# A change to a kernel

A Trainium2 kernel in Tile. Each change is traced through the code before it is run; then its result is given, and at the end why.

## The inputs

The reference program's inputs, by name, type and shape:

~~~text
L0_attn_x: float32 [16, 512, 128]
L0_attn_qkv_w: float32 [384, 128]
L0_attn_qkv_b: float32 [384]
L0_attn_proj_w: float32 [128, 128]
L0_attn_proj_b: float32 [128]
L0_ffn_router_w: float32 [160, 128]
L0_ffn_expert_bias: float32 [160]
L0_ffn_w_gate: float32 [160, 64, 128]
L0_ffn_w_down: float32 [160, 128, 64]
L0_ffn_w_gate_shared: float32 [64, 128]
L0_ffn_w_down_shared: float32 [128, 64]
L0_c: float32 [16, 128]
L0_wmod: float32 [128, 768]
~~~

## The kernel

This version passes the check below. Parts that the changes do not touch are left out, as marked.

~~~python
from contextlib import ExitStack
from itertools import chain
from types import SimpleNamespace
import concourse.bass as bass
import concourse.tile as tile
from concourse import mybir
# ... lines 7 to 12 stand in the diff
PSUM = bass.MemoryType.PSUM
SA, CA, GA, SB, CB, GB = range(6)
NB = 16
S = 512
D = 128
P = 128
NBLK = S // P
H = 16
HD = 8
HP = 32
NG = H * HP // P
# ... lines 24 to 32 stand in the diff
SCALE = HD ** -0.5
OFF = [sum(S - P * a for a in range(i)) for i in range(NBLK + 1)]
@with_exitstack
# ... lines 36 to 43 stand in the diff
    def load_x(eng, b):
        eng.dma_start(
            out=x[:, b * NBLK : (b + 1) * NBLK, :],
            in_=t["x"][b].rearrange("(n p) d -> p n d", p=P),
# ... lines 48 to 74 stand in the diff
    eps = const.tile([P, 1], FP, tag="eps", name="eps")
    nc.vector.memset(eps, EPS)
    mod = const.tile([D, 6, NB], FP, tag="mod", name="mod")
    with tc.tile_pool(name="pmod", bufs=1, space=PSUM) as pp, tc.tile_pool(
        name="smod", bufs=1
    ) as sp:
        sc = sp.tile([D, NB], FP)
        nc.scalar.activation(sc, cT, AF.Silu)
        pm = pp.tile([D, 6, NB], FP)
        for k in range(6):
            nc.tensor.matmul(
                pm[:, k, :], lhsT=wmod[:, k * D : (k + 1) * D], rhs=sc, start=True, stop=True
            )
        nc.vector.tensor_copy(mod, pm)
        for k in (CA, CB):
            nc.vector.tensor_scalar(mod[:, k, :], mod[:, k, :], 1.0, None, ALU.add)
        for k in (GA, GB):
            g = mod[:, k, :]
            sign = sp.tile([D, NB], FP)
            nc.vector.tensor_scalar(sign, g, 0.0, 2.0, ALU.is_ge, ALU.mult)
            nc.vector.tensor_scalar(sign, sign, 1.0, None, ALU.subtract)
            mag = sp.tile([D, NB], FP)
            nc.vector.tensor_scalar(mag, g, -1.0, None, ALU.mult)
            nc.vector.tensor_tensor(mag, mag, g, ALU.max)
            nc.vector.tensor_scalar(mag, mag, 0.25, None, ALU.max)
# ... lines 100 to 106 stand in the diff
        nc.vector.bn_aggr(stat[:, n, :], six)
    def invert(stat, sl):
        nc.scalar.activation(stat[:, sl, 1], stat[:, sl, 1], AF.Sqrt, bias=eps)
        nc.vector.reciprocal(stat[:, sl, 1], stat[:, sl, 1])
    def normalized(pool, stat, n):
        xn = pool.tile([P, D], FP, tag="xn", name="xn", bufs=4)
        nc.vector.tensor_scalar(
            xn, x[:, n, :], stat[:, n, 0:1], stat[:, n, 1:2], ALU.subtract, ALU.mult
        )
        return xn
    def first_statistics(blocks):
        for n in range(blocks.start, blocks.stop):
            moments(stat1, n)
# ... lines 120 to 127 stand in the diff
def attention(tc, c, x, mod, statistics, normalization):
    nc = tc.nc
    stat1, stat2 = statistics
    first_statistics, moments, normalized = normalization
    with ExitStack() as ctx:
        sb = ctx.enter_context(tc.tile_pool(name="attn", bufs=2))
        pads = ctx.enter_context(tc.tile_pool(name="pads", bufs=1))
        ps = ctx.enter_context(tc.tile_pool(name="attn_ps", bufs=1, space=PSUM))
        def bank2():
            return ps.tile([P, 2, S], FP, tag="s", name="s", bufs=3)
        kpad = pads.tile([P, NBLK, H, HP], FP, tag="kpad", name="kpad")
        qpads = [
            pads.tile([P, NBLK, H, HP], FP, tag=f"qpad{i}", name=f"qpad{i}") for i in range(2)
        ]
        vpads = [
            pads.tile([P, NBLK, H, HP], FP, tag=f"vpad{i}", name=f"vpad{i}") for i in range(2)
        ]
        for n, pad in enumerate((kpad, qpads[0], vpads[0], qpads[1], vpads[1])):
            (nc.gpsimd if n % 2 else nc.vector).memset(pad, 0.0)
        for pad in (kpad, *vpads):
            nc.gpsimd.memset(pad[:, :, :, HD : HD + 1], 1.0)
        def masked(sc, mask):
            nc.vector.tensor_tensor(sc, sc, mask.unsqueeze(1).broadcast_to([P, 2, P]), ALU.add)
        kTs, qTs = {}, {}
        def prepare(b):
            n0 = b * NBLK
            xns = [normalized(sb, stat1, n0 + j) for j in range(NBLK)]
            yield
            pt = bank2()
            for j in range(NBLK):
                nc.tensor.transpose(pt[:, 0, j * P : (j + 1) * P], xns[j], c.ident)
            hT = sb.tile([D, S], FP, tag="hT", name="hT")
            nc.vector.tensor_scalar(
                hT, pt[:, 0, :], mod[:, CA, b : b + 1], mod[:, SA, b : b + 1], ALU.mult, ALU.add
            )
            yield
            qpad, v = qpads[b % 2], vpads[b % 2]
            for half in range(2):
                js = slice(2 * half, 2 * half + 2)
                pq = bank2()
                for jj in range(2):
                    j = 2 * half + jj
                    nc.tensor.matmul(
                        pq[:, jj, 0 : 3 * D],
                        lhsT=hT[:, j * P : (j + 1) * P],
                        rhs=c.wqkv,
                        start=True,
                        stop=True,
                    )
                qk = sb.tile([P, 2, 2 * H, HD], FP, tag="qk", name="qk")
                nc.vector.tensor_tensor(
                    qk.rearrange("p j h d -> p j (h d)"),
                    pq[:, :, 0 : 2 * D],
                    c.bqkv[:, 0 : 2 * D].unsqueeze(1).broadcast_to([P, 2, 2 * D]),
                    ALU.add,
                )
                nc.vector.tensor_tensor(
                    v[:, js, :, 0:HD],
                    pq[:, :, 2 * D : 3 * D].rearrange("p j (h d) -> p j h d", d=HD),
                    c.bqkv[:, 2 * D : 3 * D]
                    .rearrange("p (h d) -> p h d", d=HD)
                    .unsqueeze(1)
                    .broadcast_to([P, 2, H, HD]),
                    ALU.add,
                )
                yield
                ra = sb.tile([P, 2, 2 * H, HD], FP, tag="ra", name="ra", bufs=1)
                rb = sb.tile([P, 2, 2 * H, HD], FP, tag="rb", name="rb", bufs=1)
                nc.gpsimd.tensor_tensor(
                    ra, qk, c.cos[:, js, :].unsqueeze(2).broadcast_to([P, 2, 2 * H, HD]), ALU.mult
                )
                lo, hi = slice(0, HD // 2), slice(HD // 2, HD)
                for to, of in ((lo, hi), (hi, lo)):
                    nc.vector.tensor_tensor(
                        rb[:, :, :, to],
                        qk[:, :, :, of],
                        c.sin[:, js, to].unsqueeze(2).broadcast_to([P, 2, 2 * H, HD // 2]),
                        ALU.mult,
                    )
                nc.vector.tensor_tensor(
                    qpad[:, js, :, 0:HD], ra[:, :, 0:H, :], rb[:, :, 0:H, :], ALU.add
                )
                nc.gpsimd.tensor_tensor(
                    kpad[:, js, :, 0:HD], ra[:, :, H:, :], rb[:, :, H:, :], ALU.add
                )
                yield
            for g in range(NG):
                kT = kTs[b, g] = sb.tile([P, S], FP, tag="kT", name="kT", bufs=6)
                qT = qTs[b, g] = sb.tile([P, S], FP, tag="qT", name="qT", bufs=5)
                pt = bank2()
                for side, pad in ((0, kpad), (1, qpad)):
                    for j in range(NBLK):
                        nc.tensor.transpose(
                            pt[:, side, j * P : (j + 1) * P],
                            pad[:, j, 4 * g : 4 * g + 4, :].rearrange("p h d -> p (h d)"),
                            c.ident,
                        )
                nc.scalar.copy(kT, pt[:, 0, :])
                nc.vector.tensor_copy(qT, pt[:, 1, :])
                yield
        def maxima(b, g):
            kT, qT, qpad = kTs[b, g], qTs[b, g], qpads[b % 2]
            for j in range(NBLK):
                n = P * (j + 1)
                for pr in range(2):
                    sc = bank2()
                    for a in range(2):
                        r = HP * (2 * pr + a)
                        nc.tensor.matmul(
                            sc[:, a, 0:n],
                            lhsT=qT[r : r + HD, j * P : (j + 1) * P],
                            rhs=kT[r : r + HD, 0:n],
# ... lines 240 to 242 left out
                    masked(sc[:, :, n - P : n], c.mask_q)
                    h = 4 * g + 2 * pr
                    nc.vector.tensor_reduce(
                        qpad[:, j, h : h + 2, HD], sc[:, :, 0:n], AX.X, ALU.max, negate=True
                    )
        def shifted(b, g):
            pt = bank2()
            for j in range(NBLK):
                nc.tensor.transpose(
                    pt[:, 0, j * P : (j + 1) * P],
                    qpads[b % 2][:, j, 4 * g : 4 * g + 4, :].rearrange("p h d -> p (h d)"),
                    c.ident,
                )
            qm = sb.tile([P, S], FP, tag="qm", name="qm")
            nc.scalar.copy(qm, pt[:, 0, :])
            return qm
        def exponentials(b, g, pr, qm):
            kT = kTs[b, g]
            pT = sb.tile([P, 2, OFF[NBLK]], FP, tag="pT", name="pT")
            for i in range(NBLK):
                n = S - P * i
                sc = bank2()
                for a in range(2):
                    r = HP * (2 * pr + a)
                    nc.tensor.matmul(
                        sc[:, a, 0:n],
                        lhsT=kT[r : r + HD + 1, i * P : (i + 1) * P],
                        rhs=qm[r : r + HD + 1, i * P : S],
# ... lines 271 to 273 left out
                masked(sc[:, :, 0:P], c.mask_k)
                nc.scalar.activation(
                    pT[:, :, OFF[i] : OFF[i] + n], sc[:, :, 0:n], AF.Exp, scale=SCALE
                )
            return pT
        def weighted(b, g, pr, pT, av):
            v = vpads[b % 2]
            for i in range(NBLK):
                for a in range(2):
                    r = 2 * pr + a
                    nc.tensor.matmul(
                        av[HP * r : HP * (r + 1), i * P : S],
                        lhsT=v[:, i, 4 * g + r, :],
                        rhs=pT[:, a, OFF[i] : OFF[i + 1]],
                        start=(i == 0),
                        stop=(i == NBLK - 1),
                    )
        def collect(g, av, att):
            avs = sb.tile([P, S], FP, tag="avs", name="avs")
            nc.scalar.copy(avs, av)
            yield
            pt = bank2()
            for j in range(NBLK):
                nc.tensor.transpose(
                    pt[:, 0, j * P : (j + 1) * P], avs[:, j * P : (j + 1) * P], c.ident
                )
            wide = pt[:, 0, :].rearrange("p (j h d) -> p j h d", j=NBLK, d=HP)
            rs = sb.tile([P, NBLK, P // HP], FP, tag="rs", name="rs")
            nc.vector.reciprocal(rs, wide[:, :, :, HD])
            n = HD * P // HP
            nc.vector.tensor_tensor(
                att[:, :, g * n : (g + 1) * n].rearrange("p j (h d) -> p j h d", d=HD),
                wide[:, :, :, 0:HD],
                rs.unsqueeze(3).broadcast_to([P, NBLK, P // HP, HD]),
                ALU.mult,
            )
            yield
        def project(b, att):
            n0 = b * NBLK
            pt = bank2()
            for j in range(NBLK):
                nc.tensor.transpose(pt[:, 0, j * P : (j + 1) * P], att[:, j, :], c.ident)
            aT = sb.tile([D, S], FP, tag="aT", name="aT")
            nc.scalar.copy(aT, pt[:, 0, :])
            yield
            py = bank2()
            nc.tensor.matmul(py[:, 0, :], lhsT=c.wproj, rhs=aT, start=True, stop=True)
            yT = sb.tile([D, S], FP, tag="yT", name="yT")
            nc.vector.tensor_scalar(
                yT, py[:, 0, :], c.bproj, mod[:, GA, b : b + 1], ALU.add, ALU.mult
            )
            yield
            pt = bank2()
            for j in range(NBLK):
                nc.tensor.transpose(
                    pt[:, 0, j * P : (j + 1) * P], yT[:, j * P : (j + 1) * P], c.ident
                )
            xb = x[:, n0 : n0 + NBLK, :]
            nc.vector.tensor_tensor(
                xb, xb, pt[:, 0, :].rearrange("p (j d) -> p j d", d=D), ALU.add
            )
            for j in range(NBLK):
                moments(stat2, n0 + j)
            yield
        drain(prepare(0))
        first_statistics(slice(NBLK, NB * NBLK))
        ending = iter(())
        for b in range(NB):
            coming = prepare(b + 1) if b + 1 < NB else iter(())
            att = sb.tile([P, NBLK, D], FP, tag="att", name="att")
            maxima(b, 0)
            for g in range(NG):
                qm = shifted(b, g)
                if g + 1 < NG:
                    maxima(b, g + 1)
                next(ending, None)
                av = ps.tile([P, S], FP, tag="av", name="av", bufs=2)
                last = None
                for pr in range(2):
                    pT = exponentials(b, g, pr, qm)
                    if last is not None:
                        weighted(b, g, *last, av)
                    last = (pr, pT)
                    next(ending, None)
                    next(coming, None)
                weighted(b, g, *last, av)
                next(coming, None)
                ended = collect(g, av, att)
                next(ended)
                ending = chain(ending, ended)
# ... lines 364 to 397 stand in the diff
                        pl[:, jj, :],
                        lhsT=hT[:, j * P : (j + 1) * P],
                        rhs=c.wrout,
                        start=True,
                        stop=True,
                    )
                nc.vector.tensor_tensor(
                    prob[:, 2 * half : 2 * half + 2, :],
                    pl,
# ... lines 407 to 515 stand in the diff
    import numpy as np
    bf = ml_dtypes.bfloat16
    half = HD // 2
    freqs = np.float32(1.0) / np.float32(10000.0) ** (
        np.arange(half, dtype=np.float32) / np.float32(half)
    )
    angles = np.arange(S, dtype=np.float32)[:, None] * freqs[None, :].astype(np.float32)
    cos, sin = np.cos(angles), np.sin(angles)
    by_block = lambda a: np.ascontiguousarray(
# ... lines 525 to 542 stand in the diff
    import concourse.bacc as bacc
    from concourse.bass_utils import run_bass_kernel_spmd
    a = {k.removeprefix("L0_"): np.asarray(v) for k, v in inputs.items()}
    arrays = {
        "x": a["attn_x"],
        "cT": a["c"].T,
        "wmod": a["wmod"],
        "wqkvT": a["attn_qkv_w"].T,
        "bqkv": a["attn_qkv_b"],
        "wprojT": a["attn_proj_w"].T,
        "bproj": a["attn_proj_b"].reshape(D, 1),
        "wroutT": a["ffn_router_w"].T,
# ... lines 555 to 561 stand in the diff
    nc = bacc.Bacc("TRN2", target_bir_lowering=False, num_devices=1)
    given, aps = {}, {}
    for name, v in arrays.items():
        v = np.ascontiguousarray(v)
        given[f"in_{name}"] = v
        aps[name] = nc.dram_tensor(
            f"in_{name}", v.shape, mybir.dt.from_np(v.dtype), kind="ExternalInput"
        ).ap()
    out = nc.dram_tensor("out", _OUT, FP, kind="ExternalOutput").ap()
    with tile.TileContext(nc) as tc:
        block_kernel(tc, aps, out)
    r = run_bass_kernel_spmd(nc, [given], core_ids=[0])
    return r.results[0]["out"]
~~~

## The check

Each version is built for the chip and then run in the instruction-level simulator with its race detector on. The run must end, and the outputs must be finite and agree with the reference within bounds. A version can fail by a data race, a semaphore race, a deadlock, NaN or inf, wrong values, a read of memory that it has not written, or a refusal by the build. The simulator fills memory that was never written with NaN and refuses most reads of bytes that still belong to an earlier tile. Tile gives a tile its slot at its first write; tiles of one tag take their slots in the order in which the code first writes them, while other ready work may be reordered; a deadlock over slots is found when the kernel is built.

## Change 1, to the kernel above

~~~diff
--- before.py
+++ after.py
@@ -7,6 +7,7 @@
 from concourse._compat import with_exitstack
 FP = mybir.dt.float32
 BF = mybir.dt.bfloat16
+I32 = mybir.dt.int32
 AF = mybir.ActivationFunctionType
 ALU = mybir.AluOpType
 AX = mybir.AxisListType
@@ -24,9 +25,13 @@
 E = 160
 I = 64
 NC = E * I // P
-NT = 4
-ET = E // NT
-CT = ET // 2
+NGR = 4
+GB_ = NB // NGR
+TB = GB_ * NBLK
+TOPK = 8
+NK = TOPK * TB + NC - 1
+FAR = 1e30
+TINY = 1e-30
 EPS = 1e-5
 TOPK_EPS = 1e-9
 ROUTED = 2.5
@@ -36,8 +41,11 @@
 def block_kernel(ctx: ExitStack, tc: tile.TileContext, t: dict, out: bass.AP):
     nc = tc.nc
     const = ctx.enter_context(tc.tile_pool(name="const", bufs=1))
-    def load(name, shape, dt=FP, rows=False):
-        dst = const.tile(shape, dt, tag=name, name=name)
+    stats = ctx.enter_context(tc.tile_pool(name="stats", bufs=4))
+    early = ExitStack()
+    early_pool = early.enter_context(tc.tile_pool(name="early", bufs=1))
+    def load(name, shape, dt=FP, rows=False, pool=const):
+        dst = pool.tile(shape, dt, tag=name, name=name)
         nc.sync.dma_start(out=dst, in_=t[name].partition_broadcast(P) if rows else t[name])
         return dst
     x = const.tile([P, NB * NBLK, D], FP, tag="x", name="x")
@@ -48,27 +56,33 @@
         )
     load_x(nc.gpsimd, 0)
     cT = load("cT", [D, NB])
-    wmod = load("wmod", [D, 6 * D])
+    wmod = load("wmod", [D, 6 * D], pool=early_pool)
     c = SimpleNamespace(
         ident=load("ident", [P, P]),
-        wqkv=load("wqkvT", [D, 3 * D]),
-        bqkv=load("bqkv", [P, 3 * D], rows=True),
-        cos=load("cos", [P, NBLK, HD]),
-        sin=load("sin", [P, NBLK, HD]),
-        mask_q=load("mask_q", [P, P]),
-        mask_k=load("mask_k", [P, P]),
+        wqkv=load("wqkvT", [D, 3 * D], pool=early_pool),
+        bqkv=load("bqkv", [P, 3 * D], rows=True, pool=early_pool),
+        cos=load("cos", [P, NBLK, HD], pool=early_pool),
+        sin=load("sin", [P, NBLK, HD], pool=early_pool),
+        mask_q=load("mask_q", [P, P], pool=early_pool),
+        mask_k=load("mask_k", [P, P], pool=early_pool),
     )
     for b in range(1, NB):
         load_x(nc.sync if b % 2 else nc.gpsimd, b)
-    c.wproj = load("wprojT", [D, D])
+    c.wproj = load("wprojT", [D, D], pool=early_pool)
     c.bproj = load("bproj", [D, 1])
-    c.identb = load("identb", [P, P], BF)
     c.wrout = load("wroutT", [D, E])
     c.bias_e = load("bias_e", [P, E], rows=True)
     c.wgs = load("wgsT", [D, I])
     c.wds = load("wdsT", [I, D])
-    c.sel = load("sel", [3 * ET, CT, P], BF)
-    c.wg = const.tile([D, NC, P], FP, tag="wg", name="wg")
+    c.bias_p = load("bias_p", [NC, 2])
+    c.onesb = load("onesb", [P, P], BF)
+    c.ones = load("ones", [P, 1])
+    c.earlier = load("earlier", [P, P], BF)
+    c.pairs = load("pairs", [NC, 2, NC])
+    c.spread = load("spread", [NC, 2, E])
+    c.blocks = load("blocks", [P, NK])
+    c.slots = load("slots", [P, NK])
+    c.wg = const.tile([D, NC, P + 2], FP, tag="wg", name="wg")
     for k in range(8):
         sl = slice(k * NC // 8, (k + 1) * NC // 8)
         nc.gpsimd.dma_start(out=c.wg[:, sl, :], in_=t["wgT"][:, sl, :])
@@ -100,7 +114,6 @@
             nc.vector.tensor_tensor(g, sign, mag, ALU.mult)
     stat1 = const.tile([P, NB * NBLK, 2], FP, tag="stat1", name="stat1")
     stat2 = const.tile([P, NB * NBLK, 2], FP, tag="stat2", name="stat2")
-    stats = ctx.enter_context(tc.tile_pool(name="stats", bufs=4))
     def moments(stat, n):
         six = stats.tile([P, 6], FP, tag="six", name="six")
         nc.vector.bn_stats(six, x[:, n, :])
@@ -120,8 +133,9 @@
         invert(stat1, blocks)
     first_statistics(slice(0, NBLK))
     attention(tc, c, x, mod, (stat1, stat2), (first_statistics, moments, normalized))
+    early.close()
     invert(stat2, slice(0, NB * NBLK))
-    experts(tc, c, t["wdT"], x, mod, stat2, normalized, out)
+    experts(tc, c, t, x, mod, stat2, normalized, out)
 def drain(steps):
     for _ in steps:
         pass
@@ -364,34 +378,69 @@
             drain(coming)
             ending = chain(ending, project(b, att))
         drain(ending)
-def experts(tc, c, wdT, x, mod, stat2, normalized, out):
+def experts(tc, c, t, x, mod, stat2, normalized, out):
     nc = tc.nc
-    LAG = 2
     with ExitStack() as ctx:
-        wp = ctx.enter_context(tc.tile_pool(name="wd", bufs=1))
+        wp = ctx.enter_context(tc.tile_pool(name="moew", bufs=1))
+        gp = ctx.enter_context(tc.tile_pool(name="group", bufs=2))
         sb = ctx.enter_context(tc.tile_pool(name="moe", bufs=2))
         ps = ctx.enter_context(tc.tile_pool(name="moe_ps", bufs=2, space=PSUM))
+        def bank(shape=None, dt=FP):
+            return ps.tile(shape or [P, S], dt, tag="m", name="m", bufs=4)
         wd = wp.tile([P, NC, D], FP, tag="wd", name="wd")
         for k in range(8):
             sl = slice(k * NC // 8, (k + 1) * NC // 8)
-            nc.sync.dma_start(out=wd[:, sl, :], in_=wdT[:, sl, :])
-        hTs, cTs = {}, {}
-        def route(b):
-            n0 = b * NBLK
-            xns = [normalized(sb, stat2, n0 + j) for j in range(NBLK)]
-            yield
-            pt = ps.tile([P, S], FP, tag="m", name="pt")
-            for j in range(NBLK):
-                nc.tensor.transpose(pt[:, j * P : (j + 1) * P], xns[j], c.ident)
-            hT = sb.tile([D, S], FP, tag="hT", name="hT")
-            hTs[b] = hT
-            nc.vector.tensor_scalar(
-                hT, pt, mod[:, CB, b : b + 1], mod[:, SB, b : b + 1], ALU.mult, ALU.add
-            )
-            yield
+            nc.sync.dma_start(out=wd[:, sl, :], in_=t["wdT"][:, sl, :])
+        xg = [tc.dram_tile([NK * P, D], FP, name=f"xg{i}") for i in range(2)]
+        yg = [tc.dram_tile([NK * P, D], FP, name=f"yg{i}") for i in range(2)]
+        class Group:
+            def __init__(self, g):
+                self.g = g
+                self.h = gp.tile([P, TB, D], FP, tag="h", name="h")
+                self.gate = gp.tile([P, GB_, D], FP, tag="gate", name="gate")
+                self.scale = gp.tile([P, TB], FP, tag="scale", name="scale")
+                self.idx = gp.tile([P, TB, 8], I32, tag="idx", name="idx")
+                self.shift = gp.tile([P, NK, 2], FP, tag="shift", name="shift")
+                self.pid = gp.tile([1, NK], I32, tag="pid", name="pid")
+                self.m = gp.tile([P, TB, E], BF, tag="m", name="m", bufs=1)
+                self.before = gp.tile([P, TB + 1, E], BF, tag="before", name="before", bufs=1)
+                self.xg, self.yg = xg[g % 2], yg[g % 2]
+        def route(gr, i):
+            b = gr.g * GB_ + i
+            n0, t0 = b * NBLK, i * NBLK
+            h = gr.h[:, t0 : t0 + NBLK, :]
+            pr = bank()
+            for n, kind in enumerate((SB, CB, GB)):
+                nc.tensor.matmul(
+                    pr[:, n * D : (n + 1) * D],
+                    lhsT=mod[:, kind, b : b + 1].broadcast_to([D, P]),
+                    rhs=c.ident,
+                    start=True,
+                    stop=True,
+                )
+            row = sb.tile([P, 2, D], FP, tag="row", name="row")
+            nc.scalar.copy(row.rearrange("p n d -> p (n d)"), pr[:, 0 : 2 * D])
+            nc.scalar.copy(gr.gate[:, i, :], pr[:, 2 * D : 3 * D])
+            for j in range(NBLK):
+                nc.vector.tensor_scalar(
+                    h[:, j, :],
+                    x[:, n0 + j, :],
+                    stat2[:, n0 + j, 0:1],
+                    stat2[:, n0 + j, 1:2],
+                    ALU.subtract,
+                    ALU.mult,
+                )
+            wide = [P, NBLK, D]
+            nc.vector.tensor_tensor(h, h, row[:, 1:2, :].broadcast_to(wide), ALU.mult)
+            nc.vector.tensor_tensor(h, h, row[:, 0:1, :].broadcast_to(wide), ALU.add)
+            pt = bank()
+            for j in range(NBLK):
+                nc.tensor.transpose(pt[:, j * P : (j + 1) * P], h[:, j, :], c.ident)
+            hT = sb.tile([D, S], FP, tag="hT", name="hT", bufs=1)
+            nc.scalar.copy(hT, pt)
             prob = sb.tile([P, NBLK, E], FP, tag="prob", name="prob", bufs=1)
             for half in range(2):
-                pl = ps.tile([P, 2, E], FP, tag="m", name="pl")
+                pl = bank([P, 2, E])
                 for jj in range(2):
                     j = 2 * half + jj
                     nc.tensor.matmul(
@@ -407,109 +456,276 @@
                     c.bias_e.unsqueeze(1).broadcast_to([P, 2, E]),
                     ALU.add,
                 )
-                yield
             nc.scalar.activation(prob, prob, AF.Sigmoid)
-            top = sb.tile([P, NBLK, 8], FP, tag="top", name="top", bufs=1)
-            marked = sb.tile([P, NBLK, E], FP, tag="marked", name="marked", bufs=1)
+            top = sb.tile([P, NBLK, 8], FP, tag="top", name="top")
             for j in range(NBLK):
                 nc.vector.max(top[:, j, :], prob[:, j, :])
                 nc.vector.match_replace(
-                    out=marked[:, j, :],
+                    out=prob[:, j, :],
                     in_to_replace=top[:, j, :],
                     in_values=prob[:, j, :],
                     imm_value=-1.0,
                 )
-            yield
-            rs = sb.tile([P, NBLK], FP, tag="rs", name="rs", bufs=1)
+            m = gr.m[:, t0 : t0 + NBLK, :]
+            nc.vector.tensor_scalar(m, prob, 0.0, None, ALU.is_lt)
+            if i == 0:
+                nc.gpsimd.memset(gr.before[:, 0, :], 0.0)
+            for j in range(NBLK):
+                nc.vector.tensor_tensor(
+                    gr.before[:, t0 + j + 1, :], gr.before[:, t0 + j, :], m[:, j, :], ALU.add
+                )
+            rs = gr.scale[:, t0 : t0 + NBLK]
             nc.vector.tensor_reduce(rs, top, AX.X, ALU.add)
             nc.vector.tensor_scalar(rs, rs, TOPK_EPS, None, ALU.add)
             nc.vector.reciprocal(rs, rs)
-            comb = sb.tile([P, NBLK, E], FP, tag="comb", name="comb", bufs=1)
-            nc.vector.scalar_tensor_tensor(comb, marked, 0.0, prob, ALU.is_lt, ALU.mult)
-            for j in range(NBLK):
+            nc.vector.tensor_scalar(rs, rs, ROUTED, None, ALU.mult)
+            ph = bank()
+            nc.tensor.matmul(ph[:I, :], lhsT=c.wgs, rhs=hT, start=True, stop=True)
+            us = sb.tile([I, S], FP, tag="us", name="us", bufs=1)
+            nc.scalar.activation(us, ph[:I, :], AF.Silu)
+            py = bank()
+            for j in range(NBLK):
+                nc.tensor.matmul(
+                    py[:, j * D : (j + 1) * D],
+                    lhsT=us[:, j * P : (j + 1) * P],
+                    rhs=c.wds,
+                    start=True,
+                    stop=True,
+                )
+            sh = sb.tile([P, NBLK, D], FP, tag="sh", name="sh", bufs=1)
+            nc.vector.tensor_tensor(
+                sh,
+                py.rearrange("p (j d) -> p j d", d=D),
+                gr.gate[:, i : i + 1, :].broadcast_to(wide),
+                ALU.mult,
+            )
+            xb = x[:, n0 : n0 + NBLK, :]
+            nc.vector.tensor_tensor(xb, xb, sh, ALU.add)
+        def place(gr):
+            pc = bank([NC, 2])
+            for a in range(2):
+                nc.tensor.matmul(
+                    pc[:, a : a + 1],
+                    lhsT=gr.before[:, TB, :].rearrange("p (k a) -> p a k", a=2)[:, a, :],
+                    rhs=c.onesb[:, 0:1],
+                    start=True,
+                    stop=True,
+                )
+            num = gp.tile([NC, 6], FP, tag="num", name="num", bufs=1)
+            whole = gp.tile([NC, 1], I32, tag="whole", name="whole", bufs=1)
+            nc.vector.tensor_copy(num[:, 0:1], pc[:, 0:1])
+            nc.vector.tensor_tensor(num[:, 1:2], num[:, 0:1], pc[:, 1:2], ALU.add)
+            nc.vector.tensor_scalar(whole, num[:, 1:2], float(P - 1), None, ALU.add)
+            nc.vector.tensor_scalar(whole, whole, 7, None, ALU.arith_shift_right)
+            nc.vector.tensor_copy(num[:, 2:3], whole)
+            pe = bank([NC, 2])
+            for a in range(2):
+                nc.tensor.matmul(
+                    pe[:, a : a + 1],
+                    lhsT=c.pairs[:, a, :],
+                    rhs=num[:, 2:3],
+                    start=True,
+                    stop=True,
+                )
+            edge = gp.tile([NC, 2], FP, tag="edge", name="edge", bufs=1)
+            nc.vector.tensor_copy(edge, pe)
+            nc.vector.tensor_scalar(num[:, 3:4], edge[:, 0:1], float(P), None, ALU.mult)
+            nc.vector.tensor_tensor(num[:, 4:5], num[:, 0:1], num[:, 3:4], ALU.add)
+            nc.vector.tensor_tensor(num[:, 5:6], num[:, 1:2], num[:, 3:4], ALU.add)
+            pb = bank([P, E])
+            for n, col in enumerate((3, 0)):
+                nc.tensor.matmul(
+                    pb,
+                    lhsT=num[:, col : col + 1].broadcast_to([NC, P]),
+                    rhs=c.spread[:, n, :],
+                    start=(n == 0),
+                    stop=(n == 1),
+                )
+            first = gp.tile([P, E], FP, tag="first", name="first", bufs=1)
+            nc.vector.tensor_scalar(first, pb, 1.0, None, ALU.add)
+            ended = gp.tile([NC, NK], FP, tag="ended", name="ended", bufs=1)
+            nc.vector.tensor_scalar(ended, c.blocks[:NC, :], edge[:, 1:2], None, ALU.is_ge)
+            of = gp.tile([NC, NK], FP, tag="of", name="of", bufs=1)
+            nc.vector.tensor_scalar(of, c.blocks[:NC, :], edge[:, 0:1], None, ALU.is_ge)
+            nc.vector.tensor_tensor(of, of, ended, ALU.subtract)
+            pp = bank([1, NK])
+            nc.tensor.matmul(pp, lhsT=c.ones[:NC, :], rhs=ended, start=True, stop=True)
+            nc.vector.tensor_scalar(gr.pid, pp, float(NC - 1), None, ALU.min)
+            lim = gp.tile([P, 2, NK], FP, tag="lim", name="lim", bufs=1)
+            for a in range(2):
+                pl = bank([P, NK])
+                nc.tensor.matmul(
+                    pl,
+                    lhsT=num[:, 4 + a : 5 + a].broadcast_to([NC, P]),
+                    rhs=of,
+                    start=True,
+                    stop=True,
+                )
+                nc.vector.tensor_tensor(lim[:, a, :], pl, c.slots, ALU.is_gt)
+            nc.vector.tensor_tensor(lim[:, 1, :], lim[:, 1, :], lim[:, 0, :], ALU.subtract)
+            nc.vector.tensor_scalar(lim, lim, 1.0, FAR, ALU.subtract, ALU.mult)
+            for a in range(2):
+                pl = bank([P, NK])
+                nc.tensor.matmul(
+                    pl,
+                    lhsT=c.bias_p[:, a : a + 1].broadcast_to([NC, P]),
+                    rhs=of,
+                    start=True,
+                    stop=True,
+                )
+                nc.vector.tensor_tensor(gr.shift[:, :, a], pl, lim[:, a, :], ALU.add)
+            for u in range(TB // 2):
+                pk = bank([P, 2, E])
+                for jj in range(2):
+                    j = 2 * u + jj
+                    for w, r in ((c.onesb, gr.before), (c.earlier, gr.m)):
+                        nc.tensor.matmul(
+                            pk[:, jj, :],
+                            lhsT=w,
+                            rhs=r[:, j, :],
+                            start=(r is gr.before),
+                            stop=(r is gr.m),
+                        )
+                key = sb.tile([P, 2, E], FP, tag="key", name="key", bufs=1)
+                nc.vector.tensor_tensor(
+                    key, pk, first.unsqueeze(1).broadcast_to([P, 2, E]), ALU.add
+                )
+                nc.vector.tensor_tensor(key, key, gr.m[:, 2 * u : 2 * u + 2, :], ALU.mult)
+                eight = sb.tile([P, 2, 8], FP, tag="eight", name="eight")
+                for jj in range(2):
+                    nc.vector.max(eight[:, jj, :], key[:, jj, :])
                 nc.vector.tensor_scalar(
-                    comb[:, j, :], comb[:, j, :], rs[:, j : j + 1], ROUTED, ALU.mult, ALU.mult
-                )
-            yield
-            parts = sb.tile([P, NBLK * NT, 3, ET], BF, tag="parts", name="parts", bufs=1)
-            rest = comb.rearrange("p j (t e) -> p (j t) e", e=ET)
-            nc.vector.tensor_copy(parts[:, :, 0, :], rest)
-            nc.vector.tensor_tensor(rest, rest, parts[:, :, 0, :], ALU.subtract)
-            nc.vector.tensor_copy(parts[:, :, 1, :], rest)
-            nc.vector.tensor_tensor(parts[:, :, 2, :], rest, parts[:, :, 1, :], ALU.subtract)
-            yield
-            cT = sb.tile([3 * ET, NT, S], BF, tag="cT", name="cT")
-            cTs[b] = cT
-            for q in range(NT):
-                pc = ps.tile([3 * ET, S], BF, tag="m", name="pc")
-                for j in range(NBLK):
-                    nc.tensor.transpose(
-                        pc[:, j * P : (j + 1) * P],
-                        parts[:, j * NT + q, :, :].rearrange("p k e -> p (k e)"),
-                        c.identb,
+                    gr.idx[:, 2 * u : 2 * u + 2, :], eight, 1.0, None, ALU.subtract
+                )
+                for jj in range(2):
+                    j = 2 * u + jj
+                    for k in range(8):
+                        s = nc.gpsimd.indirect_dma_start(
+                            out=gr.xg[:, :],
+                            out_offset=bass.IndirectOffsetOnAxis(
+                                ap=gr.idx[:, j, k : k + 1], axis=0
+                            ),
+                            in_=gr.h[:, j, :],
+                            in_offset=None,
+                        ).ins
+                        tc.declare_no_dep(
+                            s, group=f"scatter{gr.g}", reason="every slot is written once"
+                        )
+                        tc.add_to_no_dep_group(f"scatter{gr.g}", s)
+        def compute(gr, q):
+            n = min(4, NK - 4 * q)
+            xs = sb.tile([P, 4, D], FP, tag="xs", name="xs", bufs=3)
+            nc.sync.dma_start(
+                out=xs[:, :n, :],
+                in_=gr.xg[4 * q * P : (4 * q + n) * P, :].rearrange("(n p) d -> p n d", p=P),
+            )
+            pt = bank()
+            for j in range(n):
+                nc.tensor.transpose(pt[:, j * P : (j + 1) * P], xs[:, j, :], c.ident)
+            xT = sb.tile([P, S], FP, tag="xT", name="xT")
+            nc.vector.tensor_copy(xT[:, : n * P], pt[:, : n * P])
+            pids = [
+                nc.values_load(
+                    gr.pid[0:1, 4 * q + j : 4 * q + j + 1],
+                    engines=[mybir.EngineType.PE],
+                    min_val=0,
+                    max_val=NC - 1,
+                    skip_runtime_bounds_check_because="it counts pairs, and is clipped",
+                )
+                for j in range(n)
+            ]
+            pu = ps.tile([P, 4, 256], FP, tag="u", name="u", bufs=2)
+            for j in range(n):
+                nc.tensor.matmul(
+                    pu[:, j, 0 : P + 2],
+                    lhsT=xT[:, j * P : (j + 1) * P],
+                    rhs=c.wg[:, bass.ds(pids[j], 1), :].rearrange("p o n -> p (o n)"),
+                    start=True,
+                    stop=True,
+                )
+            z = sb.tile([P, 4, 2], FP, tag="z", name="z", bufs=3)
+            zi = sb.tile([P, 4, 2], FP, tag="zi", name="zi", bufs=3)
+            nc.vector.tensor_tensor(
+                z[:, :n, :], pu[:, :n, P : P + 2], gr.shift[:, 4 * q : 4 * q + n, :], ALU.add
+            )
+            nc.vector.tensor_scalar(zi[:, :n, :], z[:, :n, :], 0.0, TINY, ALU.is_equal, ALU.mult)
+            nc.vector.tensor_tensor(pu[:, :n, P : P + 2], z[:, :n, :], zi[:, :n, :], ALU.add)
+            nc.vector.reciprocal(zi[:, :n, :], pu[:, :n, P : P + 2])
+            u = sb.tile([P, 4, P + 2], FP, tag="su", name="su", bufs=2)
+            nc.scalar.activation(u[:, :n, :], pu[:, :n, 0 : P + 2], AF.Silu)
+            nc.vector.tensor_tensor(zi[:, :n, :], zi[:, :n, :], u[:, :n, P : P + 2], ALU.mult)
+            hw = u[:, :n, 0:P].rearrange("p n (a i) -> p n a i", a=2)
+            nc.vector.tensor_tensor(
+                hw,
+                hw,
+                zi[:, :n, :].unsqueeze(3).broadcast_to([P, n, 2, I]),
+                ALU.mult,
+            )
+            pt = bank()
+            for j in range(n):
+                nc.tensor.transpose(
+                    pt[:, j * P : (j + 1) * P], u[:, j, 0:P], c.ident
+                )
+            hwT = sb.tile([P, S], FP, tag="hwT", name="hwT")
+            nc.scalar.copy(hwT[:, : n * P], pt[:, : n * P])
+            py = bank()
+            for j in range(n):
+                nc.tensor.matmul(
+                    py[:, j * D : (j + 1) * D],
+                    lhsT=hwT[:, j * P : (j + 1) * P],
+                    rhs=wd[:, bass.ds(pids[j], 1), :].rearrange("p o n -> p (o n)"),
+                    start=True,
+                    stop=True,
+                )
+            y = sb.tile([P, 4, D], FP, tag="y", name="y")
+            (nc.vector.tensor_copy if q % 3 else nc.scalar.copy)(
+                y[:, :n, :].rearrange("p n d -> p (n d)"), py[:, : n * D]
+            )
+            nc.sync.dma_start(
+                out=gr.yg[4 * q * P : (4 * q + n) * P, :].rearrange("(n p) d -> p n d", p=P),
+                in_=y[:, :n, :],
+            )
+        def combine(gr, i):
+            b = gr.g * GB_ + i
+            n0, t0 = b * NBLK, i * NBLK
+            o = sb.tile([P, NBLK, D], FP, tag="o", name="o", bufs=1)
+            for j in range(NBLK):
+                got = sb.tile([P, 8, D], FP, tag="got", name="got")
+                for k in range(8):
+                    nc.gpsimd.indirect_dma_start(
+                        out=got[:, k, :],
+                        out_offset=None,
+                        in_=gr.yg[:, :],
+                        in_offset=bass.IndirectOffsetOnAxis(
+                            ap=gr.idx[:, t0 + j, k : k + 1], axis=0
+                        ),
                     )
-                nc.scalar.copy(cT[:, q, :], pc)
-                yield
-        def finish(b, acc):
-            n0 = b * NBLK
-            oT = sb.tile([D, S], FP, tag="oT", name="oT")
-            nc.vector.tensor_scalar(oT, acc, mod[:, GB, b : b + 1], None, ALU.mult)
-            yield
-            pt = ps.tile([P, S], FP, tag="m", name="pt")
-            for j in range(NBLK):
-                nc.tensor.transpose(pt[:, j * P : (j + 1) * P], oT[:, j * P : (j + 1) * P], c.ident)
-            o = sb.tile([P, NBLK, D], FP, tag="o", name="o")
-            nc.vector.tensor_tensor(
-                o,
-                x[:, n0 : n0 + NBLK, :],
-                pt.rearrange("p (j d) -> p j d", d=D),
-                ALU.add,
-            )
+                s = sb.tile([P, D], FP, tag="s", name="s")
+                nc.vector.tensor_reduce(s, got.rearrange("p k d -> p d k"), AX.X, ALU.add)
+                nc.vector.scalar_tensor_tensor(
+                    o[:, j, :],
+                    s,
+                    gr.scale[:, t0 + j : t0 + j + 1],
+                    gr.gate[:, i, :],
+                    ALU.mult,
+                    ALU.mult,
+                )
+            nc.vector.tensor_tensor(o, o, x[:, n0 : n0 + NBLK, :], ALU.add)
             nc.sync.dma_start(out=out[b].rearrange("(n p) d -> p n d", p=P), in_=o)
-            yield
-        def up(b, k):
-            m = I if k < 0 else P
-            ph = ps.tile([P, S], FP, tag="ph", name="ph")
-            w = c.wgs if k < 0 else c.wg[:, k, :]
-            nc.tensor.matmul(ph[:m, :], lhsT=w, rhs=hTs[b], start=True, stop=True)
-            h = sb.tile([P, S], FP, tag="h", name="h", bufs=4)
-            nc.scalar.activation(h[:m, :], ph[:m, :], AF.Silu)
-            if k >= 0:
-                pc = ps.tile([P, S], FP, tag="cb", name="cb")
-                nc.tensor.matmul(
-                    pc, lhsT=c.sel[:, k % CT, :], rhs=cTs[b][:, k // CT, :], start=True, stop=True
-                )
-                nc.vector.tensor_tensor(h, h, pc, ALU.mult)
-            return h
-        def down(acc, k, h):
-            m = I if k < 0 else P
-            nc.tensor.matmul(
-                acc,
-                lhsT=c.wds if k < 0 else wd[:, k, :],
-                rhs=h[:m, :],
-                start=(k < 0),
-                stop=(k == NC - 1),
-            )
-        drain(route(0))
-        ending = iter(())
-        for b in range(NB):
-            coming = route(b + 1) if b + 1 < NB else iter(())
-            acc = ps.tile([D, S], FP, tag="acc", name="acc")
-            waiting = []
-            for k in range(-1, NC):
-                waiting.append((k, up(b, k)))
-                if len(waiting) > LAG:
-                    down(acc, *waiting.pop(0))
-                if k in (2, 5):
-                    next(ending, None)
-                if k >= 20 and k % 4 == 0:
-                    next(coming, None)
-            for one in waiting:
-                down(acc, *one)
-            drain(ending)
-            drain(coming)
-            ending = finish(b, acc)
-        drain(ending)
+        def arrive(g):
+            gr = Group(g)
+            for i in range(GB_):
+                route(gr, i)
+            place(gr)
+            return gr
+        groups = [arrive(0)]
+        for g in range(NGR):
+            if g + 1 < NGR:
+                groups.append(arrive(g + 1))
+            for q in range((NK + 3) // 4):
+                compute(groups[g], q)
+            for i in range(GB_):
+                combine(groups[g], i)
 _OUT = (NB, S, D)
 def _constants():
     import ml_dtypes
@@ -525,18 +741,25 @@
         a.reshape(NBLK, P, HD).transpose(1, 0, 2).astype(np.float32)
     )
     above = np.triu(np.ones((P, P), np.float32), k=1) * np.float32(-1e30)
-    sel = np.zeros((3, ET, CT, P), np.float32)
-    for k in range(CT):
-        sel[:, 2 * k, k, :I] = 1.0
-        sel[:, 2 * k + 1, k, I:] = 1.0
+    pair, expert = np.arange(NC), np.arange(E)
+    slot, block = np.arange(P), np.arange(NK)
     return {
         "cos": by_block(np.concatenate([cos, cos], -1)),
         "sin": by_block(np.concatenate([-sin, sin], -1)),
         "ident": np.eye(P, dtype=np.float32),
-        "identb": np.eye(P, dtype=np.float32).astype(bf),
+        "onesb": np.ones((P, P), bf),
+        "ones": np.ones((P, 1), np.float32),
+        "earlier": np.triu(np.ones((P, P)), k=1).astype(bf),
+        "pairs": np.stack(
+            [pair[:, None] < pair[None, :], pair[:, None] <= pair[None, :]], 1
+        ).astype(np.float32),
+        "spread": np.stack(
+            [pair[:, None] == expert // 2, (pair[:, None] == expert // 2) & (expert % 2 == 1)], 1
+        ).astype(np.float32),
+        "blocks": np.tile(block.astype(np.float32), (P, 1)),
+        "slots": (slot[:, None] + P * block[None, :]).astype(np.float32),
         "mask_q": above,
         "mask_k": above.T,
-        "sel": sel.reshape(3 * ET, CT, P).astype(bf),
     }
 def kernel(**inputs):
     import numpy as np
@@ -555,7 +778,14 @@
         "bias_e": a["ffn_expert_bias"],
         "wgsT": a["ffn_w_gate_shared"].T,
         "wdsT": a["ffn_w_down_shared"].T,
-        "wgT": a["ffn_w_gate"].transpose(2, 0, 1).reshape(D, NC, P),
+        "bias_p": a["ffn_expert_bias"].reshape(NC, 2),
+        "wgT": np.concatenate(
+            [
+                a["ffn_w_gate"].transpose(2, 0, 1).reshape(D, NC, P),
+                a["ffn_router_w"].T.reshape(D, NC, 2),
+            ],
+            -1,
+        ),
         "wdT": a["ffn_w_down"].transpose(0, 2, 1).reshape(NC, P, D).transpose(1, 0, 2),
     }
     arrays |= _constants()
~~~

### Trace

1. The hunks in the diff's order.
 - Constants: `NT`, `ET`, `CT` go. `NGR = 4`, `GB_ = 4`, `TB = 16`, `TOPK = 8`, `NK = 8*16 + 80 - 1 = 207`, `FAR`, `TINY` and `I32` come.
 - `block_kernel`: pool `stats` opens earlier; a new pool `early` holds the attention weights and closes after attention; `load` takes a pool.
 - Constants on chip: `identb` and `sel` go; `bias_p`, `onesb`, `ones`, `earlier`, `pairs`, `spread`, `blocks`, `slots` come; `wg` widens to 130 columns.
 - `experts`: rewritten as `Group`, `route`, `place`, `compute`, `combine`, `arrive`. It uses DRAM tiles `xg`, `yg` (two each, 26496 rows), PSUM tags `m` (4) and `u` (2), and pools `moew`, `group`, `moe`.
 - Host: the new arrays, and router columns appended to `wgT`.

2. PSUM space. Tag `m` holds at most 512 fp32, one bank, times 4. `pu` is 4*256*4 = 4096 bytes, two banks, times 2. The sum is 8 banks. Each `pu[:, j, 0 : P + 2]` starts at a multiple of 1024 bytes and is 520 bytes long, so none crosses a bank. Two share a bank, but each is a finished single matmul, so clearing bits loses nothing. Closed.

3. SBUF space in the experts phase, per partition, padded to 32 bytes.
 - `const`: `x` 32768, `wg` 41600, and the rest 8256 (ident 512, cT 64, bproj 32, wrout 640, bias_e 640, wgs 256, wds 512, bias_p 32, onesb 256, ones 32, earlier 256, pairs 640, spread 1280, blocks 832, slots 832, eps 32, mod 384, stat1 and stat2 1024) = 82624. `stats` adds 128 and `wd` 40960.
 - `group`: h 16384, gate 4096, scale 128, idx 1024, shift 3328, pid 1664, m 5120, before 5440, num, whole and edge 96, first 640, ended and of 1664, lim 1664 = 41248.
 - `moe`: row 2048, hT 2048, prob 2560, top 256, us 2048, sh 2048, key 1280, eight 128, xs 6144, xT 4096, z and zi 192, su 4160, hwT 4096, y 4096, o 2048, got 8192, s 1024 = 46464.
 - Total 211424 against about 212,800 (about 208 KiB). It fits, by about 1,400 bytes.

4. SBUF in the attention phase: 82624 + 128 + early 7936 = 90688; pads 5*8192 = 40960; `attn` tags xn 2048, hT 4096, qk 4096, ra and rb 4096, kT 12288, qT 10240, qm 4096, pT 20480, avs 4096, rs 128, aT 4096, yT 4096, att 4096 = 77952. Total 209600, which fits. `early` closes above `stats`, in stack order, and its last readers are in attention. Tile tracks the reuse by `wd`.

5. Routing. `match_replace` now writes over `prob`; `m` is `prob < 0`, set for the eight chosen experts. `top` was taken before. `before[:, 0]` is zeroed at `i == 0`, and each later row adds one block of `m`; values reach at most 16, exact in bf16. `hT` is written and read in the same call. Closed.

6. Slot numbers. `earlier[k, m] = 1` for k < m gives the count of earlier tokens in the block; `onesb` on `before[:, j]` gives earlier blocks. `first` is 128*start, plus the first expert's count for odd experts, plus 1. `key*m` has exactly eight nonzero entries, so `max` gives them all and `idx = key - 1`. Are blocks bounded? The sum of ceilings over 80 pairs is at most 128 + 79 = 207, so the index stays below 26496. Are slots unique? Within a pair the odd expert follows the even one; yes.

7. Block to pair. `ended` sums to the count of finished pairs, clipped to 79, so `pid` is in range for `bass.ds(pids[j], 1)`. `of` is one for the owning pair. `lim` is 0 or 1 before `(lim - 1) * FAR`, so `shift` is the bias or about -1e30. `NC` = 80 rows serve all K = 80 matmuls. Closed.

8. Engines. No GpSimd operand is in PSUM. No VectorE instruction takes two PSUM inputs: `z` reads `pu` and `gr.shift`, and the write back to `pu` is fp32, which the Trainium skill's PSUM page allows. The zero-step `lhsT` still takes partitions from dim 0. Matmul pairs are bf16 with bf16 or fp32 with fp32.

9. Slots of group tiles. `arrive(1)` takes the second copy of `h`, `idx`, `gate`. `arrive(2)` is traced after `combine(0)`, the last reader of group 0's tiles. `m` and `before` have one slot, whose last read is in the previous `place`. `pu` is used and freed within one `compute`. No cycle appears.

10. Ordering of the scatters. The skill's DMA page says DMAs on one queue are not ordered and wants unique destinations within a scatter. Step 6 gives unique slots over all 128 scatters of a group, so `declare_no_dep` drops only edges between disjoint rows. Only scatters are added to these groups, so the edges to group 0's reads of `xg[0]` remain as far as the printed code shows. How the race detector regards a declared exemption is not printed.

11. Who writes `xg`? The only writer is the scatter, `out=gr.xg[:, :]`, with indices from `gr.idx`. A group writes 16*128*8 = 16384 rows. The reader is `in_=gr.xg[4 * q * P : (4 * q + n) * P, :]`, q = 0 to 51, the last with n = 3: 204 + 3 = 207 blocks, all 26496 rows. So 10112 rows per group are read without having been written in it. For group 0 nothing wrote them earlier: no fill of `xg` exists in the diff. With ceilings, a partial block already ends in empty slots, and the final blocks past the total are wholly empty. This holds for every input.

12. Does masking absorb it? Those rows hold NaN by the check's rule. If the run went on past the load, `nc.sync.dma_start` would bring them into `xs`, the transpose would carry them to `xT`, and the up matmul would give NaN in those slots' partitions of `pu`. Then `z = NaN + (-1e30)` would be NaN; `is_equal` would add nothing useful, and `reciprocal`, `Silu` and the product with `zi` would remain NaN. `FAR` protects only against finite garbage. A true transpose keeps slots apart, and `combine` gathers only indexed rows, so the final outputs might stay finite, but NaN would stand on the way in `xs`, `pu`, `u` and `y`.

13. `yg` is written in full, 207 blocks, before `combine` reads it. In `combine`, `got` is written for all eight k before its reduce. No further fault.

14. Weighing. Arithmetic, space and slot order close. The unwritten rows of `xg` are met in `compute(groups[0], q)` on every schedule. Race treatment of the exempt scatters is only possible. The NaN fill most likely shows as a non-finite value when the first partial block is computed; a refused read of unwritten DRAM is the near alternative. A pass would need DRAM tiles filled with something finite, or non-finite intermediates tolerated. The forecast is NaN on the way.

Verdict before the run: it produces NaN or inf (chance of passing: 35 in 100).

### Result

The version produced NaN or inf.

~~~text
NonfiniteError: xg0_9816 has 2176 nan elements, 3.3203125%
~~~

## Trying a fix

Steps 11 and 12 found this: `xg0_9816` is `xg[0]`, and 2176 NaN elements are 17 unwritten rows of `D` = 128; the percentage gives 65536 elements, one four-block read. Both `xg` tiles need finite rows before their first load, so a fill of every row has to stand before their first scatter; the masking comes only after that read.

~~~diff
--- before.py
+++ after.py
@@ -394,4 +394,11 @@
         xg = [tc.dram_tile([NK * P, D], FP, name=f"xg{i}") for i in range(2)]
         yg = [tc.dram_tile([NK * P, D], FP, name=f"yg{i}") for i in range(2)]
+        zero = wp.tile([P, D], FP, tag="zero", name="zero")
+        nc.vector.memset(zero, 0.0)
+        for dst in xg:
+            nc.sync.dma_start(
+                out=dst[:, :].rearrange("(n p) d -> p n d", p=P),
+                in_=zero.unsqueeze(1).broadcast_to([P, NK, D]),
+            )
         class Group:
             def __init__(self, g):
~~~

Each fill covers all 26496 rows, and groups 2 and 3 reuse finite rows. The fills stay outside the scatter groups, so their write order should remain tracked. `zero` raises the SBUF total to 211936 of about 212,800 bytes. The remaining risks are whether exempt scatters all keep their edge to the fill, and faults in the dynamic weight reads or the gathers that the NaN hid. A pass is somewhat more likely than not. Chance of passing: 68 in 100.

The patched version passed the check.

The pass confirms that filling both `xg` tiles ends the unwritten read, and it met no race report for the fills and exempt scatters; the patched version was not run on a chip. It cures the fault and keeps the whole change. It spends 512 bytes of SBUF per partition and writes rows that scatters overwrite. The fills could also stand before `attention`, with the tiles allocated there and the zeros in `early_pool`.

## Why change 1 failed

The check decides the case: memory that was never written holds NaN, so a load of whole blocks needs every row written, whether or not its result is used later. Before the change these lines did not exist: `experts` kept its activations on chip and ran every pair of experts over whole 512-column tiles, with no padded DRAM buffer.

The code gathers only rows named by `gr.idx`, and the up and down matmuls keep each slot in its own row. Whether a non-finite leftover in HBM would stay in its row through an fp32 PE transpose was not tested, so harm on a chip is unclear.

The trace in hindsight. The forecast before the run was right, and step 11 decided it by counting the rows written against the rows read. Steps 3 and 4 hold: 211424 and 209600 recount correctly. For step 10, the patched version keeps the exempt scatters, adds the fills in front of them and met no race report. The hidden faults feared in the try's forecast, in the dynamic weight reads or the gathers, did not appear. Step 12's "A true transpose keeps slots apart" stays untested for NaN: the first run stopped on the NaN, and the patched version brings none.

To carry over. When a change scatters rows into a padded DRAM buffer and then loads the buffer in whole blocks, compare the rows written with the rows loaded, and look for a fill before the first load even if the padding is masked later.
